# A change to a kernel

A Trainium2 kernel in raw Bass. Each change is traced through the code before it is run; then its result is given, and at the end why.

## The inputs

From the reference program:

~~~python
kernel_name = 'mk_sandwich_d1_jaxref_r8_877b7d'
~~~

The reference program's inputs, by name, type and shape:

~~~text
L0_attn_x: float32 [1, 2048, 128]
L0_attn_W0: float32 [128, 128]
L0_attn_Wkv: float32 [256, 128]
L0_attn_bkv: float32 [256]
L0_attn_eta: float32 []
L0_ffn_Wqkv: float32 [6, 128, 3072]
L0_ffn_q_scale: float32 [6, 64]
L0_ffn_k_scale: float32 [6, 64]
L0_ffn_Wo: float32 [6, 1024, 128]
L0_ffn_ln_g: float32 [6, 128]
L0_ffn_ln_b: float32 [6, 128]
L0_ffn_W1: float32 [6, 128, 682]
L0_ffn_b1: float32 [6, 682]
L0_ffn_W2: float32 [6, 341, 128]
L0_ffn_b2: float32 [6, 128]
~~~

## The kernel

This version passes the check below. Parts that the changes do not touch are left out, as marked.

~~~python
from contextlib import ExitStack
import concourse.bass as bass
from concourse import mybir
F32 = mybir.dt.float32
BF16 = mybir.dt.bfloat16
I32 = mybir.dt.int32
ALU = mybir.AluOpType
ACT = mybir.ActivationFunctionType
AX = mybir.AxisListType
P = 128
TOKENS = 2048
TILES = TOKENS // P
LAYERS = 6
QUAD = 4
GROUPS = TILES // QUAD
STEPS = LAYERS * TILES
LASTG = (LAYERS - 1) * GROUPS
ALLG = LAYERS * GROUPS
HEADS, HD, WIN = 16, 64, 32
NWIN = P // WIN
KEYS = 2 * WIN
PAIRS = HEADS // 2
HID = 341
HBLK = [(0, 128), (128, 128), (256, HID - 256)]
EPS = 1e-5
QK_SCALE = 8.0
LEVELS = 7
SEED = float(0x5F3759DF)
RA, RB, RC, RD, R4 = 0.4517456106905988, 1.5027395617164994, 2.121015328620893, 0.7667312148036857, 0.2740586127947685
ROUNDS = LEVELS - 1
BLK = P // 2
UNITS = [(0, 2), (2, 2), (4, 4), (8, 4), (12, 4)]
R_A = 4
WHOLE_P = []
WHOLE_H = []
NRING = 4
LOAD_M = 15
LOAD_W = 8
def group_at(s, lag):
    n = s - lag
    return n // QUAD if n >= 0 and n % QUAD == 0 and n // QUAD < ALLG else -1
def chunk_at(s, j):
    return QUAD * (s + 1) + j if 0 <= s < GROUPS - 1 else -1
def unit_at(s, lag):
    u = s - lag + 2
    return u if 1 <= u < len(UNITS) else -1
def build(nc, x_d, wvT_d, w0T_d, bv_d, eta_d, wqk_d, scale_d, mvT_d, wo_d, w1_d, w2_d, par_d,
          ident_d, rep_d, mask_d, rope_d, kfac_d, level_d, out_d):
    ctx = ExitStack()
    with ctx:
        def sb(name, shape, dt=F32):
            return ctx.enter_context(nc.sbuf_tensor(name, shape, dt))
        def sem(name):
            return ctx.enter_context(nc.semaphore(name))
        ident = sb("ident", [P, P])
        rep16 = sb("rep16", [P, P], BF16)
        mask16 = sb("mask16", [P, 2, 512], BF16)
        rope = sb("rope", [P, TILES, 4 * HD])
        kfac = sb("kfac", [P, 1])
        qk_scales = sb("qk_scales", [P, LAYERS, 4 * HD])
        wqk = sb("wqk", [P, 2, 2 * HEADS * HD])
        neg_half = sb("neg_half", [P, QUAD])
        eps = sb("eps", [P, QUAD])
        eta_bc = sb("eta_bc", [P, 1])
        coef = sb("coef", [P, 2])
        x0T = sb("x0T", [P, TILES, P])
        x0S = sb("x0S", [P, TOKENS + 1])
        x1 = sb("x1", [P, 2, 1 + TILES, HD])
        xmid = sb("xmid", [P, TILES, P])
        mvT = sb("mvT", [P, PAIRS, P])
        wo = sb("wo", [P, PAIRS, P])
        mh = sb("mh", [P, 2, 4, 4, P])
        w1 = sb("w1", [P, 2 * HID])
        w2 = sb("w2", [P, 3, P])
        par = sb("par", [P, LAYERS, 8])
        tab = sb("tab", [P, 2, 4, HD])
        qa = sb("qa", [P, 2, 2048])
        qb = sb("qb", [P, 2048])
        sq = sb("sq", [P, 2, 1024])
        ss = sb("ss", [P, 2 * HEADS, 2])
        ssc = sb("ssc", [P, 2 * HEADS])
        rg, ra, rb, rs1, rs2, rf1, rf2, rp, rn = (
            sb(n, [P, 2 * HEADS]) for n in ("rg", "ra", "rb", "rs1", "rs2", "rf1", "rf2", "rp", "rn"))
        rcon = sb("rcon", [P, 2])
        qT = sb("qT", [P, PAIRS, P])
        kT = sb("kT", [P, 2, PAIRS, WIN + P])
        mx = sb("mx", [P, HEADS])
        den = sb("den", [P, HEADS])
        rden = sb("rden", [P, HEADS])
        pr = sb("pr", [P, 2, 1024])
        pT = sb("pT", [P, 2, 512])
        u4 = sb("u4", [P, 2, NWIN, 512])
        xf = sb("xf", [P, 2, QUAD, HD])
        xh = sb("xh", [P, 512])
        xnT = xh
        bst = sb("bst", [P, QUAD, 6])
        mv = sb("mv", [P, QUAD, 2])
        vare = sb("vare", [P, QUAD])
        rstd = sb("rstd", [P, QUAD])
        mrs = sb("mrs", [P, QUAD])
        nmr = sb("nmr", [P, QUAD])
        uT = sb("uT", [P, 3, 512])
        wT = sb("wT", [P, P])
        abst = sb("abst", [P, TILES, 6])
        amv = sb("amv", [P, TILES, 2])
        avare, arstd, amrs, anmr = (sb(n, [P, TILES]) for n in ("avare", "arstd", "amrs", "anmr"))
        lbst = sb("lbst", [P, QUAD, 6])
        lmv = sb("lmv", [P, 2, QUAD, 2])
        lvare, lrstd, lmrs, lnmr = (sb(n, [P, 2, QUAD]) for n in ("lvare", "lrstd", "lmrs", "lnmr"))
        fbst = sb("fbst", [P, QUAD, 6])
        fmv = sb("fmv", [P, GROUPS, QUAD, 2])
        fvare = sb("fvare", [P, GROUPS, QUAD])
        frstd = sb("frstd", [P, GROUPS, QUAD])
        def quads(t):
            return t.rearrange("p (g k n) -> p g k n", k=QUAD, n=P)
        c_xn = quads(wqk[:, 1, :])
        c_xT = quads(pr[:, :, :].rearrange("p a n -> p (a n)"))
        c_g = sq[:, :, :].rearrange("p a n -> p (a n)").rearrange("p (g o k n) -> p g o k n", g=GROUPS, o=2, k=QUAD)
        c_mm = qa[:, 0, :].rearrange("p (g t k n) -> p g t k n", g=GROUPS, t=2, k=QUAD)
        c_inv = quads(qa[:, 1, :])
        c_q = qb[:, 0:1024].rearrange("p (g k n) -> p g k n", g=GROUPS, k=QUAD)
        c_b = [u4[:, i, 0:2, :].rearrange("p w n -> p (w n)").rearrange("p (g k n) -> p g k n", g=GROUPS, k=QUAD)
               for i in range(2)]
        x1_flat = x1[:, :, :, :].rearrange("p a t n -> p (a t n)")
        half = (1 + TILES) * HD
        c_pT = [t.rearrange("p (k n) -> p k n", k=QUAD)
                for t in (xh[:, :], xf[:, :, :, :].rearrange("p a k n -> p (a k n)"),
                          x1_flat[:, half - 512:half], x1_flat[:, 2 * half - 512:2 * half])]
        mh_flat = mh[:, 1].rearrange("p g j n -> p (g j n)")
        level = mh_flat[:, 0:(LEVELS + 1) * BLK].rearrange("p (v n) -> p v n", n=BLK)
        wvT = mh_flat[:, 1024:1024 + P]
        bv = mh_flat[:, 1152:1152 + P]
        mask_in = pT[:, :, :]
        rep_in = qT[:, 0, :]
        def c_u(c):
            return x0S[:, c * P + 1:c * P + 1 + P]
        psq = ctx.enter_context(nc.psum_tensor("psq", [P, 1024], F32))
        pss = ctx.enter_context(nc.psum_tensor("pss", [P, 1024], F32))
        ring = [ctx.enter_context(nc.psum_tensor(f"ring{i}", [P, 512], F32)) for i in range(NRING)]
        blocks = [t[:, 512 * i:512 * i + 512].rearrange("p (o k n) -> p o k n", o=2, k=QUAD) for t in (psq, pss) for i in range(2)]
        rblock = [t[:, 0:256].rearrange("p (k n) -> p k n", k=QUAD) for t in ring]
        BOTH = [slice(0, BLK), slice(BLK, P)]
        LO, HI = BOTH
        rbank = [t[:, :].rearrange("p (k n) -> p k n", k=QUAD) for t in ring]
        s_const, s_tables, s_ident, s_level = (sem(n) for n in ("s_const", "s_tables", "s_ident", "s_level"))
        wqk_ready, mw_ready, w1_ready, w2_ready = sem("wqk_ready"), sem("mw_ready"), sem("w1_ready"), sem("w2_ready")
        s_cv = sem("s_cv")
        s_lmask = sem("s_lmask")
        a_x = [sem(f"a_x{g}") for g in range(GROUPS)]
        a_bst, a_mv, a_rs, a_xn, a_tr, a_xT, a_gram, a_g = (
            sem(n) for n in ("a_bst", "a_mv", "a_rs", "a_xn", "a_tr", "a_xT", "a_gram", "a_g"))
        a_low, a_m0, a_b, a_Q, a_q, a_U, a_m, a_V, a_v = (
            sem(n) for n in ("a_low", "a_m0", "a_b", "a_Q", "a_q", "a_U", "a_m", "a_V", "a_v"))
        s_uz, s_iz = sem("s_uz"), sem("s_iz")
        l_y, l_sum = sem("l_y"), sem("l_sum")
        l_bst, l_rs = ([sem(n + str(j)) for j in range(2)] for n in ("l_bst", "l_rs"))
        l_mv, l_nmr, l_done = ([sem(f"{n}{j}") for j in range(2)] for n in ("l_mv", "l_nmr", "l_done"))
        s_kz = sem("s_kz")
        filled = [sem(f"filled{b}") for b in range(NRING)]
        freed = [sem(f"freed{b}") for b in range(NRING)]
        pk_done, pq_done = sem("pk_done"), sem("pq_done")
        rope_k, rope_q, sum_k, sum_q = sem("rope_k"), sem("rope_q"), sem("sum_k"), sem("sum_q")
        sq_k, sq_q, ss_k, ss_q = sem("sq_k"), sem("sq_q"), sem("ss_k"), sem("ss_q")
        ssc_ready, seed_ready, rg_ready, rb_ready, rs_ready, rf_ready, rp_ready, rn_ready, qn_k, qn_q = (
            sem(n) for n in ("ssc_ready", "seed_ready", "rg_ready", "rb_ready", "rs_ready", "rf_ready", "rp_ready",
                             "rn_ready", "qn_k", "qn_q"))
        pt_ready = sem("pt_ready")
        tab_ready, kprev_ready = sem("tab_ready"), sem("kprev_ready")
        s_ready, mx_ready, p_shifted, exp_done = sem("s_ready"), sem("mx_ready"), sem("p_shifted"), sem("exp_done")
        den_ready, rden_ready, p_ready = sem("den_ready"), sem("rden_ready"), sem("p_ready")
        xf_ready = sem("xf_ready")
        bst_ready, mv_ready, vare_ready, rstd_ready = sem("bst_ready"), sem("mv_ready"), sem("vare_ready"), sem("rstd_ready")
        xh_ready, mrs_ready, nmr_ready = sem("xh_ready"), sem("mrs_ready"), sem("nmr_ready")
        f_stats, f_var, f_rstd, f_norm, f_out, s_out = (
            sem(n) for n in ("f_stats", "f_var", "f_rstd", "f_norm", "f_out", "s_out"))
        NCONST, NTABLES = 3, 6
        def wait(eng, s, value):
            if isinstance(value, int) and value <= 0:
                return
            eng.wait_ge(s, value)
        ring_uses = [0]
        place = {}
        def take(what, n):
            use = ring_uses[0]
            ring_uses[0] = use + 1
            place[what, n] = use % NRING, use // NRING
            return place[what, n]
        block = ctx.enter_context(nc.Block())
        @block.tensor
        def _(pe):
            mm, tr = nc.tensor.matmul, nc.tensor.transpose
            wait(pe, s_const, 16 * NCONST)
            def project(t, n):
                tile, l = t % TILES, t // TILES
                if n in WHOLE_P:
                    return mm(psq[:, 512 * (n % 2):512 * (n % 2) + 512], x0S[:, tile * P:tile * P + P],
                              wqk[:, l % 2, 512 * n:512 * n + 512], start=True, stop=True)
                for w in range(NWIN):
                    last = mm(psq[WIN * w:WIN * w + WIN, 512 * (n % 2):512 * (n % 2) + 512],
                              x0S[:, tile * P + WIN * w:tile * P + WIN * w + WIN],
                              wqk[:, l % 2, 512 * n:512 * n + 512], start=True, stop=True)
                return last
            def halves_turned(banks, src, blocks=8):
                for blk in range(blocks):
                    for r in range(2):
                        rows = slice(64 * r, 64 * r + 64)
                        last = tr(banks[r][:, 64 * blk:64 * blk + 64], src(blk)[rows], ident[rows, rows])
                        if blk == blocks - 1:
                            last.then_inc(filled[ring.index(banks[r])], 1)
            def turn(banks, t, first):
                halves_turned(banks, lambda blk: qa[:, t % 2, (first + blk) * P:(first + blk) * P + P])
            def values(bank, t, w):
                tile, l = t % TILES, t // TILES
                for g in range(4):
                    last = mm(bank[WIN * g:WIN * g + WIN, :], x0S[:, tile * P + WIN * w:tile * P + WIN * w + WIN],
                              mh[:, l % 2, g, :, :].rearrange("p j n -> p (j n)"), start=True, stop=True)
                return last
            def mask(t):
                for g in range(4):
                    for r in range(2):
                        rows = slice(HD * r, HD * r + HD)
                        mm(pss[WIN * g:WIN * g + WIN, 512 * r:512 * r + 512], rep16[rows, WIN * g:WIN * g + WIN],
                           mask16[rows, int(t % TILES == 0), :], start=True, stop=False)
            def scores(t, half):
                for w in range(NWIN):
                    for g in range(4):
                        for r in range(2):
                            rows, pair = slice(HD * r, HD * r + HD), 4 * half + g
                            col = 512 * r + 256 * half + KEYS * w
                            last = mm(pss[WIN * g:WIN * g + WIN, col:col + KEYS], qT[rows, pair, WIN * w:WIN * w + WIN],
                                      kT[rows, t % 2, pair, WIN * w:WIN * w + KEYS],
                                      start=False, stop=(half == 1 and w == NWIN - 1))
                return last
            def mix(bank, t, part):
                for b in (2 * part, 2 * part + 1):
                    for half in range(2):
                        for w in range(NWIN):
                            slot, v_w = (t % 2, w - 1 + half) if w + half > 0 else ((t + 1) % 2, NWIN - 1)
                            last = mm(bank[WIN * w:WIN * w + WIN, 0:P],
                                      pT[:, half, b * P + WIN * w:b * P + WIN * w + WIN],
                                      u4[:, slot, v_w, b * P:b * P + P],
                                      start=(b == 0 and half == 0), stop=(b == 3 and half == 1))
                return last
            def hidden(bank, k, gate):
                h0, n = HBLK[k]
                col = h0 + gate * HID
                if (k, gate) in WHOLE_H:
                    return mm(bank[0:n, :], w1[:, col:col + n], xnT[:, :], start=True, stop=True)
                for c in range(0, n, WIN):
                    m = min(WIN, n - c)
                    last = mm(bank[c:c + m, :], w1[:, col + c:col + c + m], xnT[:, :], start=True, stop=True)
                return last
            def narrow(bank):
                for k in range(QUAD):
                    for j, (h0, n) in enumerate(HBLK):
                        n += j == 2
                        for w in range(NWIN):
                            rows = slice(WIN * w, WIN * w + WIN)
                            last = mm(bank[rows, k * P:k * P + P], uT[0:n, j, k * P + WIN * w:k * P + WIN * w + WIN],
                                      w2[0:n, j, :], start=(j == 0), stop=(j == 2))
                return last
            def merge(what, l):
                banks = [take("H%d" % j, l) for j in what]
                for bank, n in banks:
                    wait(pe, freed[bank], n)
                for k in range(4):
                    for j, (bank, n) in zip(what, banks):
                        rows = slice(HD * (j % 2), HD * (j % 2) + HD)
                        pair = 4 * (j // 2) + k
                        last = mm(ring[bank][:, k * P:k * P + P], mvT[rows, pair, :], wo[rows, pair, :], start=True, stop=True)
                        if k == 3:
                            last.then_inc(filled[bank], 1)
            def turn_in(g):
                pe.wait_ge(a_xn, g + 1)
                for k in range(QUAD):
                    last = tr(rbank[g][:, k, :], c_xn[:, g, k, :], ident[:, :])
                last.then_inc(a_tr, 1)
            def gram(g):
                pe.wait_ge(a_xT, g + 1)
                for k in range(QUAD):
                    for o in range(2):
                        for p in range(2):
                            last = mm(blocks[g][BOTH[p], o, k, :], c_xT[:, g, k, BOTH[p]], c_xT[:, g, k, BOTH[p ^ o]],
                                      start=True, stop=True)
                last.then_inc(a_gram, 1)
            def below(r, g):
                if r < ROUNDS - 1:
                    pe.wait_ge(a_b, 4 * r + g + 1)
                if r == 0:
                    pe.wait_ge(a_m0, 2 * g + 1)
                else:
                    pe.wait_ge(a_m, 4 * r - 4 + g + 1)
                if r == 1:
                    pe.wait_ge(a_v, g + 1)
                for k in range(QUAD):
                    if r < ROUNDS - 1:
                        for rows in BOTH:
                            last = mm(rblock[g][rows, k, :], c_b[r % 2][rows, g, k, :], c_mm[rows, g, 1, k, :], start=True, stop=True)
                    else:
                        last = mm(rblock[g][LO, k, :], c_g[HI, g, 1, k, :], c_inv[HI, g, k, HI], start=True, stop=True)
                last.then_inc(a_Q, 1)
            def update(r, g):
                pe.wait_ge(a_q, 4 * r + g + 1)
                if r == 0:
                    pe.wait_ge(a_m0, 2 * g + 2)
                for k in range(QUAD):
                    if r < ROUNDS - 1:
                        for rows in BOTH:
                            mm(blocks[g][rows, 0, k, :], c_q[rows, g, k, :], c_mm[rows, g, 0, k, :], start=True, stop=True)
                        for rows in BOTH:
                            last = mm(blocks[g][rows, 1, k, :], c_mm[rows, g, 0, k, :], c_q[rows, g, k, :], start=True, stop=True)
                    else:
                        last = mm(blocks[g][LO, 1, k, :], c_mm[LO, g, 0, k, :], c_q[LO, g, k, :], start=True, stop=True)
                last.then_inc(a_U, 1)
            def targets(g):
                wait(pe, s_const, 16 * NCONST)
                for k in range(QUAD):
                    last = mm(rbank[g][:, k, :], c_xT[:, g, k, :], wvT, start=True, stop=True)
                last.then_inc(a_V, 1)
            def apply_x(g):
                bank, n = take("pT", g)
                pe.wait_ge(a_m, 4 * ROUNDS - 4 + g + 1)
                wait(pe, freed[bank], n)
                for k in range(QUAD):
                    last = mm(rbank[bank][:, k, :], c_xn[:, g, k, :], c_inv[:, g, k, :], start=True, stop=True)
                last.then_inc(filled[bank], 1)
            def apply_v(g):
                bank, n = take("qp", g)
                wait(pe, freed[bank], n)
                for k in range(QUAD):
                    last = mm(rbank[bank][:, k, :], c_inv[:, g, k, :], x0T[:, QUAD * g + k, :], start=True, stop=True)
                last.then_inc(filled[bank], 1)
            def chain_w(c):
                bank, n = take("cw", c)
                if c % QUAD == 0:
                    pbank, m = place["pT", c // QUAD]
                    pe.wait_ge(freed[pbank], m + 1)
                if c > 0:
                    dbank, m = place["cd", c - 1]
                    pe.wait_ge(freed[dbank], m + 1)
                wait(pe, freed[bank], n)
                mm(ring[bank][:, 0:P], c_pT[c // QUAD][:, c % QUAD, :], wT[:, :], start=True, stop=True).then_inc(filled[bank], 1)
            def chain_d(c):
                bank, n = take("cd", c)
                wbank, m = place["cw", c]
                pe.wait_ge(freed[wbank], m + 1)
                wait(pe, freed[bank], n)
                mm(ring[bank][:, 0:P], c_xn[:, c // QUAD, c % QUAD, :], c_u(c), start=True, stop=True).then_inc(filled[bank], 1)
            def features(u):
                bank, n = take("C", u)
                t0, size = UNITS[u]
                pe.wait_ge(l_done[1], u + 1)
                wait(pe, freed[bank], n)
                for k in range(size):
                    last = tr(ring[bank][:, k * P:k * P + P], x0T[:, t0 + k, :], ident[:, :])
                last.then_inc(filled[bank], 1)
            pe.wait_ge(s_ident, 16)
            turn_in(0)
            turn_in(1)
            gram(0)
            turn_in(2)
            gram(1)
            turn_in(3)
            gram(2)
            gram(3)
            below(0, 0)
            below(0, 1)
            update(0, 0)
            targets(0)
            below(0, 2)
            below(0, 3)
            for g in range(1, GROUPS):
                update(0, g)
                targets(g)
            for r in range(1, ROUNDS - 1):
                for g in range(GROUPS):
                    below(r, g)
                for g in range(GROUPS):
                    update(r, g)
            for g in range(GROUPS):
                below(ROUNDS - 1, g)
            update(ROUNDS - 1, 0)
            update(ROUNDS - 1, 1)
            apply_x(0)
            apply_v(0)
            update(ROUNDS - 1, 2)
            update(ROUNDS - 1, 3)
            chain_w(0)
            apply_x(1)
            apply_v(1)
            chain_d(0)
            apply_x(2)
            chain_w(1)
            apply_v(2)
            chain_d(1)
            apply_x(3)
            chain_w(2)
            apply_v(3)
            chain_d(2)
            pe.wait_ge(mw_ready, 32)
            merge((0, 1), 0)
            chain_w(3)
            merge((2, 3), 0)
            chain_d(3)
            wait(pe, s_lmask, 1)
            wait(pe, s_uz, 1)
            features(0)
            for s in range(STEPS + 20):
                if chunk_at(s - 1, 1) >= 0:
                    chain_w(chunk_at(s - 1, 1))
                i = group_at(s, 14)
                if i >= 0:
                    bank, n = take("G2", i)
                    wait(pe, freed[bank], n)
                    hidden(ring[bank], 2, 1).then_inc(filled[bank], 1)
                t = s - 5
                if 0 <= t < STEPS:
                    bank, n = take("U3", t)
                    wait(pe, freed[bank], n)
                    values(ring[bank], t, 3).then_inc(filled[bank], 1)
                t = s - 4
                if 0 <= t < STEPS:
                    bank, n = take("U2", t)
# ... lines 424 to 578 left out
        def _(dve):
# ... lines 580 to 632 left out
            def chain_u(c):
                bank, n = place["cw", c]
                if c % QUAD == 0:
                    qbank, m = place["qp", c // QUAD]
                    dve.wait_ge(freed[qbank], m + 1)
                dve.wait_ge(filled[bank], n + 1)
                v.tensor_tensor(c_u(c), ring[bank][:, 0:P], c_u(c), ALU.subtract).then_inc(freed[bank], 1)
            def chain_W(c):
                bank, n = place["cd", c]
                dve.wait_ge(filled[bank], n + 1)
                v.scalar_tensor_tensor(wT[:, :], ring[bank][:, 0:P], coef[:, 1:2], wT[:, :], ALU.mult,
                                       ALU.add).then_inc(freed[bank], 1)
# ... lines 645 to 685 left out
            wait(dve, s_tables, 16 * NTABLES)
            q3 = psq[:, :].rearrange("p (h d) -> p h d", d=HD)
            a3 = [qa[:, k, :].rearrange("p (h d) -> p h d", d=HD) for k in range(2)]
            q4, b4 = (t[:, :].rearrange("p (h a d) -> p h a d", a=2, d=HD // 2) for t in (psq, qb))
            s3 = pss[:, :].rearrange("p (h j) -> p h j", j=KEYS)
            s4 = pss[:, :].rearrange("p (h e j) -> p h e j", e=2, j=WIN)
            p4 = [pr[:, k, :].rearrange("p (e h j) -> p h e j", e=2, j=WIN) for k in range(2)]
            for s in range(STEPS + 20):
                u = unit_at(s, 2)
# ... lines 695 to 699 left out
                if 0 <= t < STEPS:
                    dve.wait_ge(mx_ready, t + 1)
                    v.tensor_tensor(p4[t % 2], s4, mx[:, :].unsqueeze(2).unsqueeze(3).broadcast_to([P, HEADS, 2, WIN]),
                                    ALU.subtract).then_inc(p_shifted, 1)
                t = s - 1
                if 0 <= t < STEPS:
# ... lines 706 to 710 left out
                    v.tensor_tensor(a3[t % 2][:, 0:16, :], q3,
                                    tab[:, t % 2, 0, :].unsqueeze(1).broadcast_to([P, HEADS, HD]), ALU.mult)
                i = group_at(s, 14)
                if i >= 0:
# ... lines 715 to 724 left out
                if 0 <= t < STEPS:
                    wait(dve, sum_q, t)
                    v.tensor_tensor(b4[:, 0:16], q4[:, :, ::-1, :],
                                    tab[:, t % 2, 1, :].rearrange("p (a d) -> p a d", a=2).unsqueeze(1)
                                    .broadcast_to([P, HEADS, 2, HD // 2]), ALU.mult).then_inc(rope_q, 1)
                t = s - 5
                if 0 <= t < STEPS:
# ... lines 732 to 749 left out
                if 0 <= t < STEPS:
                    dve.wait_ge(sq_k, t + 1)
                    wait(dve, ssc_ready, t)
                    v.tensor_reduce(ss[:, 16:32, 0], sq[:, 1, :].rearrange("p (h d) -> p h d", d=HD),
                                    AX.X, ALU.add).then_inc(ss_k, 1)
                i = group_at(s, 13)
# ... lines 756 to 818 left out
                if 0 <= t < STEPS:
                    dve.wait_ge(sq_q, t + 1)
                    wait(dve, ssc_ready, t)
                    v.tensor_reduce(ss[:, 0:16, 0], sq[:, 0, :].rearrange("p (h d) -> p h d", d=HD),
                                    AX.X, ALU.add).then_inc(ss_q, 1)
                if chunk_at(s, 0) >= 0:
                    chain_W(chunk_at(s, 0))
                t = s - 0
                if 0 <= t < STEPS:
# ... lines 828 to 832 left out
                    v.tensor_tensor(a3[t % 2][:, 16:32, :], q3,
                                    tab[:, t % 2, 2, :].unsqueeze(1).broadcast_to([P, HEADS, HD]), ALU.mult)
                if chunk_at(s, 1) >= 0:
                    chain_u(chunk_at(s, 1))
# ... lines 837 to 844 left out
                if 0 <= t < STEPS:
                    wait(dve, sum_k, t)
                    v.tensor_tensor(b4[:, 16:32], q4[:, :, ::-1, :],
                                    tab[:, t % 2, 3, :].rearrange("p (a d) -> p a d", a=2).unsqueeze(1)
                                    .broadcast_to([P, HEADS, 2, HD // 2]), ALU.mult).then_inc(rope_k, 1)
                t = s - 1
                if 0 <= t < STEPS:
# ... lines 852 to 870 left out
        def _(act):
            cp = nc.scalar.copy
            wait(act, s_cv, 1)
            def normal(g):
                act.wait_ge(a_rs, R_A * (g + 1))
                for k in range(QUAD):
                    t = QUAD * g + k
                    last = nc.scalar.activation(c_xn[:, g, k, :], xmid[:, t, :], ACT.Identity, bias=anmr[:, t:t + 1],
                                                scale=arstd[:, t:t + 1])
                last.then_inc(a_xn, 1)
            def turned(g):
                act.wait_ge(a_tr, g + 1)
                cp(c_xT[:, g], rbank[g]).then_inc(a_xT, 1)
            def grammed(g):
                act.wait_ge(s_cv, 3)
                act.wait_ge(a_gram, g + 1)
                nc.scalar.activation(c_g[:, g], blocks[g], ACT.Copy, scale=coef[:, 0:1]).then_inc(a_g, 1)
            def merged(j):
                bank, n = place["H%d" % j, 0]
                act.wait_ge(filled[bank], n + 1)
                cp(mh[:, 0, :, 2 * (j % 2) + j // 2, :],
                   ring[bank][:, :].rearrange("p (k n) -> p k n", k=4)).then_inc(freed[bank], 1)
            def layer_norm(u, j):
                t0, size = UNITS[u]
                act.wait_ge(l_nmr[j], u + 1)
                for k in range(size):
                    last = nc.scalar.activation(x0T[:, t0 + k, :], (x0T, xmid)[j][:, t0 + k, :], ACT.Identity,
                                                bias=lnmr[:, j, k:k + 1], scale=lrstd[:, j, k:k + 1])
                last.then_inc(l_done[j], 1)
            def featured(u):
                t0, size = UNITS[u]
                bank, n = place["C", u]
                act.wait_ge(filled[bank], n + 1)
                cp(x0S[0:64, t0 * P:(t0 + size) * P], ring[bank][0:64, 0:size * P])
                cp(x0S[64:P, t0 * P + 1:(t0 + size) * P + 1], ring[bank][64:P, 0:size * P]).then_inc(freed[bank], 1)
# ... lines 906 to 917 left out
            for r in range(ROUNDS):
                for g in range(GROUPS):
                    act.wait_ge(a_Q, 4 * r + g + 1)
                    if r > 0:
                        act.wait_ge(a_U, 4 * r - 4 + g + 1)
                    rows = slice(0, P) if r < ROUNDS - 1 else LO
                    cp(c_q[rows, g], rblock[g][rows]).then_inc(a_q, 1)
                if r == 1:
                    wait(act, s_tables, 16 * NTABLES)
                    cp(mask16[:, :, :], mask_in)
                    cp(rep16[:, :], rep_in).then_inc(s_lmask, 1)
            for g in range(GROUPS):
                bank, n = place["pT", g]
# ... lines 931 to 945 left out
            for s in range(STEPS + 20):
# ... lines 947 to 955 left out
                if 0 <= t < STEPS:
# ... lines 957 to 959 left out
                    wait(act, kprev_ready, t)
                    nc.scalar.copy(kT[:, t % 2, :, WIN + 0:WIN + 64],
                                   ring[bank][:, :].rearrange("p (k n) -> p k n", k=PAIRS)).then_inc(freed[bank], 1)
                    bank, n = place["T1", t]
                    act.wait_ge(filled[bank], n + 1)
                    wait(act, s_ready, t - 1)
                    wait(act, kprev_ready, t)
                    nc.scalar.copy(kT[:, t % 2, :, WIN + 64:WIN + 128],
                                   ring[bank][:, :].rearrange("p (k n) -> p k n", k=PAIRS)).then_inc(freed[bank], 1)
                i = group_at(s, 13)
# ... lines 970 to 1113 left out
                if 0 <= t < STEPS:
# ... lines 1115 to 1117 left out
                    wait(act, s_ready, t - 1)
                    nc.scalar.activation(kT[:, t % 2, :, 0:WIN], kT[:, (t + 1) % 2, :, P:P + WIN],
                                         ACT.Copy, scale=kfac[:, 0:1]).then_inc(kprev_ready, 1)
                i = group_at(s, 14)
# ... lines 1122 to 1137 left out
        def _(pool):
# ... lines 1139 to 1141 left out
            def roots(mean_var, n, t_var, t_rstd, t_mrs, t_nmr, step, base):
                mean, var = (mean_var[:, :, k:k + 1].rearrange("p k o -> p (k o)") for k in range(2))
                g_.tensor_tensor(t_var, var, eps[:, 0:n], ALU.add).then_inc(step, 1)
                pool.wait_ge(step, base + 1)
                g_.tensor_tensor(t_rstd, t_var, neg_half[:, 0:n], ALU.pow).then_inc(step, 1)
                pool.wait_ge(step, base + 2)
                g_.tensor_tensor(t_mrs, mean, t_rstd, ALU.mult).then_inc(step, 1)
                pool.wait_ge(step, base + 3)
                return g_.tensor_scalar(t_nmr, t_mrs, -1.0, None, ALU.mult)
            def layer_norm(u, j):
                size = UNITS[u][1]
                pool.wait_ge(l_mv[j], u + 1)
                wait(pool, l_done[j], u)
                roots(lmv[:, j, 0:size, :], size, lvare[:, j, 0:size], lrstd[:, j, 0:size], lmrs[:, j, 0:size],
                      lnmr[:, j, 0:size], l_rs[j], 3 * u).then_inc(l_nmr[j], 1)
            for g in range(GROUPS):
                pool.wait_ge(a_mv, g + 1)
                part = slice(QUAD * g, QUAD * g + QUAD)
                roots(amv[:, part, :], QUAD, avare[:, part], arstd[:, part], amrs[:, part], anmr[:, part], a_rs,
                      R_A * g).then_inc(a_rs, 1)
# ... lines 1162 to 1176 left out
            wait(pool, s_tables, 16 * NTABLES)
            p4 = [pr[:, k, :].rearrange("p (e h j) -> p e h j", e=2, j=WIN) for k in range(2)]
            a3 = [qa[:, k, :].rearrange("p (h d) -> p h d", d=HD) for k in range(2)]
            for s in range(0, STEPS + 20):
                t = s - 3
# ... lines 1182 to 1205 left out
                if 0 <= t < STEPS:
                    pool.wait_ge(rn_ready, t + 1)
                    pool.wait_ge(sum_k, t + 1)
                    g_.tensor_tensor(a3[t % 2][:, 16:32, :], a3[t % 2][:, 16:32, :],
                                     rn[:, 16:32].unsqueeze(2).broadcast_to([P, HEADS, HD]), ALU.mult).then_inc(qn_k, 1)
                i = group_at(s, 20)
                if i >= LASTG:
# ... lines 1213 to 1221 left out
                if 0 <= t < STEPS:
                    pool.wait_ge(rn_ready, t + 1)
                    pool.wait_ge(sum_q, t + 1)
                    g_.tensor_tensor(a3[t % 2][:, 0:16, :], a3[t % 2][:, 0:16, :],
                                     rn[:, 0:16].unsqueeze(2).broadcast_to([P, HEADS, HD]), ALU.mult).then_inc(qn_q, 1)
                t = s - 5
                if 0 <= t < STEPS:
                    pool.wait_ge(rden_ready, t + 1)
                    g_.tensor_tensor(p4[t % 2], p4[t % 2], rden[:, :].unsqueeze(1).unsqueeze(3).broadcast_to([P, 2, HEADS, WIN]),
                                     ALU.mult).then_inc(p_ready, 1)
                i = group_at(s, 10)
# ... lines 1233 to 1249 left out
        def _(sp):
            x_v = x_d.rearrange("(t p) d -> p t d", p=P)
            def load_x(g):
                sp.dma_start(xmid[:, QUAD * g:QUAD * g + QUAD, :], x_v[:, QUAD * g:QUAD * g + QUAD, :]).then_inc(a_x[g], 16)
# ... lines 1254 to 1266 left out
            def load_m(l):
                sp.dma_start(mvT[:, :, :], mvT_d[l]).then_inc(mw_ready, 16)
                sp.dma_start(wo[:, :, :], wo_d[l].rearrange("(a p) n -> p a n", p=P)).then_inc(mw_ready, 16)
            def load_w1(l):
                sp.dma_start(w1[:, :], w1_d[l]).then_inc(w1_ready, 16)
            def load_w2(l):
                sp.dma_start(w2[:, 0:2, :], w2_d[l, 0:256, :].rearrange("(a p) n -> p a n", p=P)).then_inc(w2_ready, 16)
                sp.dma_start(w2[0:HID + 1 - 256, 2, :], w2_d[l, 256:HID + 1, :]).then_inc(w2_ready, 16)
# ... lines 1275 to 1281 left out
            for s in range(STEPS + 20):
                i = group_at(s, 8)
                if i >= 0:
# ... lines 1285 to 1287 left out
                    wait(sp, xh_ready, i)
                    tiles = slice(1 + QUAD * g, 1 + QUAD * g + QUAD)
                    sp.dma_start(xf[:, 0], x1[:, 0, tiles, :]).then_inc(xf_ready, 16)
                    sp.dma_start(xf[1:P, 1], x1[0:P - 1, 1, tiles, :]).then_inc(xf_ready, 16)
# ... lines 1292 to 1317 left out
def constants():
    import numpy as np
    ident = np.eye(P, dtype=np.float32)
    i = (np.arange(P) % WIN)[:, None]
    j = np.arange(KEYS)[None, :]
    hide = (i < j - WIN) | (i > j)
    mask = np.zeros((P, 2, 8, KEYS), np.float32)
    mask[:, :, :, :] = np.where(hide, np.float32(-1e30), np.float32(0))[:, None, None, :]
    mask[:, 1, ::NWIN, :WIN] = -1e30
    rep = (i == np.arange(P)[None, :] % WIN).astype(np.float32)
    half = np.arange(0, HD, 2, dtype=np.float64)
    inv_freq = (1.0 / np.float32(10000.0) ** (half.astype(np.float32) / np.float32(HD))).astype(np.float32)
    t = np.arange(TOKENS, dtype=np.float32)
    freqs = (t[:, None] * inv_freq[None, :]).astype(np.float64)
    base = (half + 0.4 * HD) / (1.4 * HD)
    power = ((np.arange(TOKENS) % P) - P // 2)[:, None] / (WIN // 2)
    scale = base[None, :] ** power
    cos, sin = np.cos(freqs), np.sin(freqs)
# ... lines 1336 to 1339 left out
    rope = np.stack(tabs, 1).astype(np.float32)
    rope = np.ascontiguousarray(rope.reshape(TILES, P, 4 * HD).transpose(1, 0, 2))
    kfac = np.tile(np.concatenate([base, base]) ** (P // (WIN // 2)), 2).astype(np.float32)[:, None]
    r, c = np.arange(P)[:, None] % BLK, np.arange(BLK)[None, :]
# ... lines 1344 to 1351 left out
def kernel(L0_attn_x, L0_attn_W0, L0_attn_Wkv, L0_attn_bkv, L0_attn_eta, L0_ffn_Wqkv, L0_ffn_q_scale,
# ... lines 1353 to 1358 left out
    wqkv, qs, ks = f(L0_ffn_Wqkv), f(L0_ffn_q_scale), f(L0_ffn_k_scale)
    swap = lambda a: np.concatenate([a[:, HD // 2:], a[:, :HD // 2]], 1)
    inner = HEADS * HD
    par = np.zeros((LAYERS, P, 8), np.float32)
    par[:, :, 0], par[:, :, 1] = f(L0_ffn_ln_g), f(L0_ffn_ln_b)
# ... lines 1364 to 1367 left out
    arrays = {
# ... lines 1369 to 1373 left out
        "wqk": f(wqkv[:, :, :2 * inner]),
        "scales": f(np.stack([qs, swap(qs), ks, swap(ks)], 1).reshape(LAYERS, 4 * HD)),
        "mvT": f(wqkv[:, :, 2 * inner:].transpose(0, 2, 1).reshape(LAYERS, PAIRS, P, P).transpose(0, 2, 1, 3)),
        "wo": f(L0_ffn_Wo),
# ... lines 1378 to 1381 left out
    }
    nc = bacc.Bacc("TRN2", target_bir_lowering=False, num_devices=1)
    ins = [nc.dram_tensor(f"in_{n}", a.shape, F32, kind="ExternalInput").ap() for n, a in arrays.items()]
    out = nc.dram_tensor("out", (TOKENS, P), F32, kind="ExternalOutput").ap()
# ... lines 1386 to 1389 left out
~~~

## The check

Each version is built for the chip and then run in the instruction-level simulator with its race detector on. The run must end, and the outputs must be finite and agree with the reference within bounds. A version can fail by a data race, a semaphore race, a deadlock, NaN or inf, wrong values, a read of memory that it has not written, or a refusal by the build. The simulator fills memory that was never written with NaN and refuses most reads of bytes that still belong to an earlier tile.

## Change 1, to the kernel above

~~~diff
--- before.py
+++ after.py
@@ -217,10 +217,10 @@
                 return last
             def mask(t):
                 for g in range(4):
-                    for r in range(2):
-                        rows = slice(HD * r, HD * r + HD)
-                        mm(pss[WIN * g:WIN * g + WIN, 512 * r:512 * r + 512], rep16[rows, WIN * g:WIN * g + WIN],
-                           mask16[rows, int(t % TILES == 0), :], start=True, stop=False)
+                    for r in range(4):
+                        rows = slice(WIN * r, WIN * r + WIN)
+                        mm(pss[WIN * g:WIN * g + WIN, 256 * r:256 * r + 256], rep16[rows, WIN * g:WIN * g + WIN],
+                           mask16[rows, int(t % TILES == 0), 256 * (r % 2):256 * (r % 2) + 256], start=True, stop=False)
             def scores(t, half):
                 for w in range(NWIN):
                     for g in range(4):
~~~

### Trace

1. The diff has one hunk, in `mask(t)`. The inner loop goes from two passes to four. The row slice goes from `HD * r` (64 rows) to `WIN * r` (32 rows). The output goes from 512 to 256 columns of `pss`. The moving operand becomes a 256-column slice of `mask16`. `start=True, stop=False` stays. No semaphore, wait or allocation changes. Places touched: `pss` (two banks), `rep16`, `mask16`.

2. Are the shapes and indices legal? `pss` is `[P, 1024]` F32, so 4096 bytes, two banks of 512 columns.
 - r = 0: rows 0..31, columns 0..255, bank 0.
 - r = 1: rows 32..63, columns 256..511, bank 0.
 - r = 2: rows 64..95, columns 512..767, bank 1.
 - r = 3: rows 96..127, columns 768..1023, bank 1.

 Each output stays in one bank. Row starts 0/32/64/96 and output starts 0/32/64/96 are tile positions. Stationary is 32 x 32, moving 32 x 256, both bf16 in SBUF. All are legal.

3. Does one quarter of the rows still carry the right mask? `rep = (i == np.arange(P)[None, :] % WIN)` with `i = arange(P) % WIN`. Any 32 consecutive aligned rows therefore form one 32 x 32 identity. The old 64 rows summed two copies, -2e30 where hidden; the new 32 give -1e30. Either one removes a key after the exponential.

4. Is the mask's column slice the right one? `mask` is `[P, 2, 8, KEYS]`, and the special blocks are `::NWIN`, blocks 0 and 4. Columns 0..255 hold blocks 0..3 and 256..511 hold blocks 4..7, both with the same content. `256 * (r % 2)` matches the destination's offset within its bank. The values written by each matmul are right.

5. Are the sources ready? `cp(mask16[:, :, :], mask_in)` and `cp(rep16[:, :], rep_in).then_inc(s_lmask, 1)` write them, and `wait(pe, s_lmask, 1)` stands before the step loop. The new slices lie inside the old reads, so that guard covers them. The call of `mask(t)` and the waits around it are left out, but the hunk moves none of them.

6. What happens to the written-bits? The Trainium skill's PSUM page states that a matmul with `first_mm` clears the bits, not the data, of the whole 2 KiB bank on the quadrants it writes. Formerly bank r of quadrant g got one start matmul covering all 512 columns, so every bit ended set. Now g = 0, bank 0:
 - r = 0 clears the bank's bits, writes columns 0..255 and sets those bits.
 - r = 1 clears the bank's bits again, including 0..255, then sets only 256..511.

 Bank 1 goes the same way: r = 3 clears what r = 2 set on 512..767. The middle and last g repeat this in quadrants 1 to 3. After `mask(t)`, columns 0..255 and 512..767 hold mask data with clear bits.

7. Does a later matmul depend on those bits? `scores` writes `col = 512 * r + 256 * half + KEYS * w` with `start=False`. For half = 0, r = 0, w = 0..3 the columns are 0..255; for r = 1 they are 512..767. Those bits are clear, so each matmul overwrites: the -1e30 vanishes. Each region receives just one scores matmul, so nothing restores it. For half = 1 the columns are 256..511 and 768..1023, where bits are set and the mask is added properly.

8. Could the loss be harmless? half = 0 serves `pair = 4 * half + g`, pairs 0..3, thus heads 0..7 of 16. Their queries now attend to keys after themselves and beyond the window, on every tile and layer. The softmax over 64 keys remains finite, since raw scores are ordinary numbers, and the maximum is subtracted afterwards. Attention output for half of the heads is wrong, through six layers. Nothing closes this.

9. Do the row tiles collide? r = 0 (row tile 0) and r = 1 (row tile 32) both write bank 0 of quadrant g, issued back to back with no wait. The same page says different row tiles may not access one bank at the same time. The old code had rows 0..63 to bank 0 and rows 64..127 to bank 1. This is a real hazard on silicon and might be reported as a bank conflict; whether these writes overlap depends on timing.

10. Ranking: the cleared bits hit on every schedule, from the first tile on. The row-tile conflict is a possible earlier stop, less certain. The expected end is finite outputs that disagree with the reference because eight heads lose their mask.

Verdict before the run: it gives wrong values (chance of passing: 4 in 100).

### Result

The version failed with a data race.

~~~text
PsumBankConflict: PSUM bank conflict (core 0): PE WRITE(pss) and the earlier PE WRITE(pss) both use PSUM bank 2, partitions 0-31, and nothing orders them: the earlier instruction is PE instruction #809 and engine PE is only synchronized with PE instructions through #779. PSUM collision: two Tensor Engine matmuls from different row tiles (stationary operands at SBUF partitions 0 and 32, tiling mode 32x32) write the same PSUM bank quadrant (partitions 0-31 and 0-31) without ordering. The PE array runs different row tiles of one tiling mode concurrently; on trn2 this is NRT error 1004 (PSUM_COLLISION) at 4 or more fp32 columns per matmul and silently wrong sums at 1-2 columns.
Prior Instruction I-1062 :  PE Matmult out=[dt.float32@pss_set:[[1024, 32], [1, 256]]] in=[dt.bfloat16@mask16_set+512:[[1024, 32], [1, 256]], dt.bfloat16@rep16_set:[[128, 32], [1, 32]]] start_tensor_calc=True stop_tensor_calc=False tile_size=(32, 32) tile_position=(0, 0) 
Current Instruction I-1063 :  PE Matmult out=[dt.float32@pss_set+256:[[1024, 32], [1, 256]]] in=[dt.bfloat16@mask16_set+33536:[[1024, 32], [1, 256]], dt.bfloat16@rep16_set+4096:[[128, 32], [1, 32]]] start_tensor_calc=True stop_tensor_calc=False tile_size=(32, 32) tile_position=(32, 0) 
  F
~~~

## Trying a fix

Step 9 found it: #809 is the g = 0, r = 0 matmul (row tile 0), and r = 1 (row tile 32) writes bank 2, partitions 0-31, unordered. A repair needs one row tile per bank and quadrant, and must also close step 6's second clear.

~~~diff
--- before.py
+++ after.py
@@ -219,7 +219,7 @@
                 for g in range(4):
                     for r in range(4):
-                        rows = slice(WIN * r, WIN * r + WIN)
+                        rows = slice(HD * (r // 2), HD * (r // 2) + WIN)
                         mm(pss[WIN * g:WIN * g + WIN, 256 * r:256 * r + 256], rep16[rows, WIN * g:WIN * g + WIN],
-                           mask16[rows, int(t % TILES == 0), 256 * (r % 2):256 * (r % 2) + 256], start=True, stop=False)
+                           mask16[rows, int(t % TILES == 0), 256 * (r % 2):256 * (r % 2) + 256], start=(r % 2 == 0), stop=False)
             def scores(t, half):
                 for w in range(NWIN):
~~~

Bank 0 now takes only rows 0-31 and bank 1 only rows 64-95, so no two row tiles of one mode share a quadrant. The second piece finds clear bits, overwrites and sets them, leaving all 512 columns ready for scores to add. The 32-row, 256-column shape stays. The remaining risk is the switch to the 64-row matmuls in scores, but they start at the same partitions, 0 and 64, for the same banks. Chance of passing: 90 in 100.

The patched version passed the check.

The run confirms the patch's two edited lines together; neither was tried alone, and nothing was run on a chip. The patch cures the fault without adding order. "A repair needs one row tile per bank and quadrant" is too strict for the conflict alone: an ordering between the two row tiles' writes would also remove it. It gives up the row tiles at 32 and 96: only those at 0 and 64 remain, each used twice per quadrant of its own bank. "no two row tiles of one mode share a quadrant" holds only within one bank, since both write every quadrant, in different banks.

## Why change 1 failed

The Trainium skill's PSUM page and the message give the rule: different row tiles of one tiling mode may not write one bank and quadrant without ordering. Disjoint columns do not help, because the conflict goes by bank and quadrant. Before the change, `512 * r:512 * r + 512` gave each row tile its own bank, with one start matmul per quadrant. A chip would be harmed: at 256 columns per matmul, both sources give error 1004.

The trace in hindsight. Step 9 found the very pair that the message names. Its closing words, "whether these writes overlap depends on timing", weigh something that the check does not ask. The false step is step 10, which ranked the pair as "less certain" and expected finite outputs.

The checker asks whether something orders the two writes, not whether they overlap in one run. The loop body of `mask` is bare `mm(...)` calls with no wait or increment, so the conflict was certain at g = 0, r = 1. That is before `scores` could use any mask value and long before outputs are compared.

Steps 6 and 7 stand by the PSUM page, but no run showed the wrong values they predict, since the failing run stopped earlier. The patched version does not have that fault: `start=(r % 2 == 0)` leaves one start matmul per bank and quadrant, and the second piece overwrites where the bits are clear and sets them.

To carry over. When a change splits or moves the contraction rows of matmuls, or moves their outputs, list the PSUM bank and quadrant of each row tile's output; two row tiles of one tiling mode in one of them with no ordering between is a conflict, even at disjoint columns, and it stops the run before any wrong value is compared.
